# A change to a kernel

A Trainium2 kernel in raw Bass. Each change is traced through the code before it is run; then its result is given, and at the end why.

## The inputs

From the reference program:

~~~python
kernel_name = 'mk_adaln_d1_jaxref_r8_d2fa8e'
~~~

The reference program's inputs, by name, type and shape:

~~~text
L0_attn_x: float32 [2, 512, 256]
L0_attn_w_qkv: float32 [256, 768]
L0_attn_w_o: float32 [256, 256]
L0_attn_dw1: float32 [256, 1, 4, 128]
L0_attn_qkw: float32 [1, 4, 128, 4, 16]
L0_attn_dd_w: float32 [256, 1, 64]
L0_ffn_router_w: float32 [256, 8]
L0_ffn_gate_w: float32 [8, 256, 256]
L0_ffn_up_w: float32 [8, 256, 256]
L0_ffn_down_w: float32 [8, 256, 256]
L0_ffn_shared_gate_w: float32 [256, 256]
L0_ffn_shared_up_w: float32 [256, 256]
L0_ffn_shared_down_w: float32 [256, 256]
L0_c: float32 [2, 256]
L0_wmod: float32 [256, 1536]
~~~

## The kernel

This version passes the check below. Parts that the changes do not touch are left out, as marked.

~~~python
import concourse.bass as bass
from concourse import mybir
from contextlib import ExitStack, contextmanager
P = 128
F32 = mybir.dt.float32
BF16 = mybir.dt.bfloat16
ALU = mybir.AluOpType
ACT = mybir.ActivationFunctionType
AX = mybir.AxisListType
MASKED = 1e30
class Done:
    def __init__(self, sem):
        self.sem, self.base, self.n = sem, 0, 0
    def mark(self, ins, by=1):
        ins.then_inc(self.sem, by)
        self.n += by
        return self.base + self.n
    def now(self):
        return self.base + self.n
    def enter(self, var, per):
        saved = (self.base, self.n)
        self.base, self.n = self.base + self.n + var * per, 0
        return saved
    def leave(self, saved, times, per):
        assert self.n == per, (self.n, per)
        self.base, self.n = saved[0], saved[1] + times * per
def adaln_layer(nc, x, w_qkv, w_oT, dw1, qkw, dd_w, router_w, gate_w, up_w, down_w,
                shared_gate, shared_up, shared_down, cT, wmod, slots_in, slots_out, out):
    BT, D = x.shape
    B = cT.shape[1]
    T = BT // B
    NT = BT // P
    TI = T // P
    KT = D // P
    C, _, M4 = qkw.shape
# ... lines 36 to 39 left out
    E = router_w.shape[1]
    F = gate_w.shape[2]
    NSLOT = slots_in.shape[0] // P
# ... lines 43 to 49 left out
    with ExitStack() as ctx:
        def sb(name, shape, dt=F32):
            return ctx.enter_context(nc.sbuf_tensor(name, shape, dt))
        def sem(name):
            return ctx.enter_context(nc.semaphore(name))
        bank = [ctx.enter_context(nc.psum_tensor(f"bank{i}", [P, 512], F32)) for i in range(8)]
# ... lines 56 to 60 left out
        ones = sb("ones", [P, P])
# ... lines 62 to 64 left out
        rstd = sb("rstd", [P, NT])
# ... lines 66 to 68 left out
        dw1_s = early[:, KT * 3 * D:].rearrange("p (k n) -> p k n", k=KT)
        qkw_s = sb("qkw_s", [P, C, M4])
# ... lines 71 to 74 left out
        W = sb("W", [P, NT, C * M4])
        DD = sb("DD", [P, NT, 64])
# ... lines 77 to 82 left out
        V = part(NT, D)
# ... lines 84 to 104 left out
        X = sb("X", [P, 4, T])
# ... lines 106 to 109 left out
        hT = sb("hT", [P, 2, KT, P])
# ... lines 111 to 122 left out
        gl = late[:, 0:1024].rearrange("p (a n) -> p a n", a=2)
        gh = late[:, 1024:2048].rearrange("p (a c t) -> p a c t", a=2, c=C)
# ... lines 125 to 133 left out
        zeros = stackv[:, 3 * 1024:3 * 1024 + D]
        RING = 4
        slot_x = sq.rearrange("p (r d) -> p r d", r=RING)
        slot_y = PT[:, :, :].rearrange("p a (b d) -> p (a b) d", d=D)
        slot_xT = O[:, 0:2, :].rearrange("p s (k t) -> p s k t", k=KT)
# ... lines 139 to 148 stand in the diff
        tiles_of = sb("tiles_of", [P, 3, E])
        ecmp = sb("ecmp", [P, NSLOT * E])
        slot_e = sb("slot_e", [P, NSLOT])
        slot_expert = sb("slot_expert", [P, NSLOT], mybir.dt.int32)
        row_f = sb("row_f", [P, NT])
        row_of = sb("row_of", [P, NT], mybir.dt.uint32)
        d_x, d_c, d_wm, d_w, d_out = (sem(n) for n in ("d_x", "d_c", "d_wm", "d_w", "d_out"))
        d_zero, d_gu, d_shared, d_scatter = sem("d_zero"), sem("d_gu"), sem("d_shared"), sem("d_scatter")
        d_slot = [sem(f"d_slot{i}") for i in range(RING)]
        d_y = [sem(f"d_y{i}") for i in range(RING)]
        d_back = [sem(f"d_back{i}") for i in range(NT)]
        dve_done, pool_done = sem("dve_done"), sem("pool_done")
        dve_step, pe_step, pool_step = sem("dve_step"), sem("pe_step"), sem("pool_step")
        pool_ready, ones_ready = sem("pool_ready"), sem("ones_ready")
        c_exp, c_ready, mod_mm, mod_copied = (sem(n) for n in ("c_exp", "c_ready", "mod_mm", "mod_copied"))
# ... lines 164 to 170 stand in the diff
        rows_ready, w2_ready, pair_ready, vw_ready = sem("rows_ready"), sem("w2_ready"), sem("pair_ready"), sem("vw_ready")
        own_read, sums_clear, term_ready, rsum_ready, w1r_ready, rd_ready, hk_added = (
            sem(n) for n in ("own_read", "sums_clear", "term_ready", "rsum_ready", "w1r_ready", "rd_ready", "hk_added"))
        logit_mm, logit_read, prod_ready = sem("logit_mm"), sem("logit_read"), sem("prod_ready")
        exp_done, hp_added = sem("exp_done"), sem("hp_added")
        pt_mm, pt_ready, pv_mm = sem("pt_mm"), sem("pt_ready"), sem("pv_mm")
        hp_mm, hp_ready, hv_mm = sem("hp_mm"), sem("hp_ready"), sem("hv_mm")
        o_ready, oT_mm, oT_ready, ao_mm, x1_ready = (sem(n) for n in ("o_ready", "oT_mm", "oT_ready", "ao_mm", "x1_ready"))
        n2_ready, m2_ready = sem("n2_ready"), sem("m2_ready")
        h2_ready, h2_mm, h2_T, r_mm, r_max = (sem(n) for n in ("h2_ready", "h2_mm", "h2_T", "r_mm", "r_max"))
        half_ready, one_ready, rank_mm, rows_scaled, route_ready, slot_known = (
            sem(n) for n in ("half_ready", "one_ready", "rank_mm", "rows_scaled", "route_ready", "slot_known"))
        xT_mm, xT_ready, y_ready, zeros_ready = sem("xT_mm"), sem("xT_ready"), sem("y_ready"), sem("zeros_ready")
        gu_mm, th_ready, hm_ready, hmT_mm, hmT_ready, dn_mm, dn_read, out_ready = (
            sem(n) for n in ("gu_mm", "th_ready", "hm_ready", "hmT_mm", "hmT_ready", "dn_mm", "dn_read", "out_ready"))
        C_LOGIT, C_PT, C_HP, C_ONE, C_E, C_X1 = 16, 8, 8, 1, 2, 1
# ... lines 187 to 194 left out
        def counted(done, loop, times, per):
            with loop as var:
                saved = done.enter(var, per)
                yield var
                done.leave(saved, times, per)
        def run_groups(fori, step, lag):
            for k in range(lag):
                step(0, k, False)
            with fori(0, G - 1) as g:
                for k in range(lag, STEPS + lag):
# ... lines 205 to 210 stand in the diff
            shape[axis] = n
            return a.broadcast_to(shape)
        def weight(b, t, c, r, head):
            flat = W[:, :, :].rearrange("p t w -> p (t w)")
            return flat[:, bass.ds(b * (TI * C * M4) + head + (t * C * M4 + c * M4 + r * N), 1)]
        def weights_of(tile):
            return W[:, bass.ds(tile, 1), :].rearrange("p a (c i n) -> p (a c) i n", c=C, i=4)
# ... lines 218 to 225 left out
        def run_experts(fori, step):
            for j in range(-NT, LAG):
                step(0, j, False)
            with fori(0, NSLOT // RING - 1) as i:
# ... lines 230 to 237 left out
        def _(sp):
# ... lines 239 to 244 left out
            sp.dma_start(dw1_s[:, :, :], dw1.rearrange("(k p) n -> p k n", p=P)).then_inc(d_w, 16)
            sp.dma_start(qkw_s[:, :, :], qkw.rearrange("c k m -> k c m")).then_inc(d_w, 16)
# ... lines 247 to 252 left out
            sp.dma_start(slots_in.rearrange("(a p) d -> p a d", p=P), bc(zeros, 1, NSLOT)).then_inc(d_zero, 16)
# ... lines 254 to 258 left out
            sp.wait_ge(hk_mm, B * 8)
            sp.wait_ge(hk_copied, B * 8)
# ... lines 261 to 263 left out
            sp.wait_ge(pair_ready, B * G * 2 * TI + C_ONE)
            load_expert(shared_s, shared_gate, shared_up, shared_down, d_shared)
            for r in range(RING):
                sp.sem_inc(d_y[r], 16)
            with sp.Fori(0, NSLOT // RING) as i:
# ... lines 269 to 276 left out
        def _(pool):
# ... lines 278 to 281 left out
            for m in (ident, ident_b):
                pool.affine_select(out=m[:, :], in_=m[:, :], compare_op=ALU.not_equal, fill=1.0,
                                   base=0, pattern=[[-1, P]], channel_multiplier=1)
            pool.affine_select(out=mask_b[:, :], in_=mask_b[:, :], compare_op=ALU.is_ge, fill=MASKED,
# ... lines 286 to 291 stand in the diff
                               base=-1, pattern=[[1, P]], channel_multiplier=-1)
            pool.affine_select(out=below[:, :, :], in_=below[:, :, :], compare_op=ALU.is_ge, fill=0.0,
                               base=-1, pattern=[[1, E], [-1, E]], channel_multiplier=0)
            pool.iota(start_of[:, :], pattern=[[P, NT]], base=0, channel_multiplier=0,
                      allow_small_or_imprecise_dtypes=True)
            pool.iota(slot_no[:, :], pattern=[[1, NSLOT]], base=0, channel_multiplier=0,
                      allow_small_or_imprecise_dtypes=True)
            pool.iota(eio[:, :], pattern=[[1, E]], base=0, channel_multiplier=0,
                      allow_small_or_imprecise_dtypes=True).then_inc(pool_ready, 1)
            pool.wait_ge(pool_ready, 1)
            pool.sem_inc(pair_ready, C_ONE)
            pool.sem_inc(vw_ready, C_ONE)
            pool.wait_ge(d_zero, 16)
            pool.wait_ge(proj_copied, NT + C_E)
            with pool.Fori(0, B) as b:
                pool.wait_ge(x1_ready, b * TI + C_X1)
                for t in range(TI):
# ... lines 309 to 313 left out
                    pool.sem_inc(pool_step, 1)
                    pool.tensor_copy(kc[:, :, 0, :], k3)
                    pool.tensor_tensor(kc[:, :, 1, :], k3, bc(DD[:, tile, N:2 * N], 2, HD), ALU.mult).then_inc(k_ready, 1)
                    if t > 0:
                        pool.wait_ge(stack_mm, tile * 5 - 4 + STACKS.index(4))
                    pool.sem_inc(pool_step, 1)
# ... lines 320 to 322 left out
                def copy_rows(g, p, s, after=None):
# ... lines 324 to 330 left out
                    pool.sem_inc(pool_step, 1)
# ... lines 332 to 336 left out
                    if s == 0:
                        pool.sem_inc(pool_step, 1)
# ... lines 339 to 343 left out
                def diagonals(g, p, s):
                    pool.wait_ge(w2_ready, (b * G + g) * 2 + (p + 1))
                    pool.tensor_tensor(DG[:, p, s, :, :, :], bc(bc(ident[:, :], 1, 2), 1, R),
                                       bc(Wk2[:, s, :, 2 * p:2 * p + 2], 3, P), ALU.mult).then_inc(pair_ready, 1)
# ... lines 348 to 351 left out
                def step(g, k, last):
                    def term(k):
                        t, m = at(k)
                        y = YT[t][:, 0:P * (t + 1)]
                        pool.wait_ge(prod_ready, (b * G + g) * STEPS + (k + 1))
                        pool.sem_inc(pool_step, 1)
                        pool.tensor_tensor(y, y, ZT[t][:, 0:P * (t + 1)], ALU.add).then_inc(term_ready, 1)
                    def prepare(k):
                        gk, p = (g, 1) if k % STEPS < 8 else (g + 1, 0)
                        if p == 1 or not last:
                            if k % 2 == 0:
                                copy_rows(gk, p, k % 8 // 2, (b * G + g) * STEPS + (k + P_LAG + 1))
                            else:
                                diagonals(gk, p, k % 8 // 2)
                    if k < STEPS or not last:
                        term(k)
                    if k >= P_LAG and (k - P_LAG < STEPS or not last):
                        prepare(k - P_LAG)
# ... lines 370 to 377 left out
            for t in range(NT):
                pool.wait_ge(m2_ready, t + 1)
                pool.tensor_tensor(rows[:, t, :], rows[:, t, :], mod[:, t // TI, 3 * D:4 * D], ALU.add).then_inc(h2_ready, 1)
            pool.wait_ge(route_ready, 1)
            for t in range(NT):
                pool.wait_ge(rows_scaled, t + 1)
                pool.indirect_dma_start(out=slots_in[:, :], out_offset=bass.IndirectOffsetOnAxis(ap=row_of[:, t:t + 1], axis=0),
# ... lines 385 to 388 left out
            with pool.Fori(0, NSLOT // RING - 1) as i:
# ... lines 390 to 392 left out
            for r in range(RING):
                pool.wait_ge(d_y[r], 16 * (NSLOT // RING + 1))
            for t in range(NT):
                pool.indirect_dma_start(out=back[:, t, :], out_offset=None, in_=slots_out[:, :],
                                        in_offset=bass.IndirectOffsetOnAxis(ap=row_of[:, t:t + 1], axis=0)).then_inc(d_back[t], 16)
        @block.scalar
        def _(act):
            act.sem_inc(pt_ready, C_E)
# ... lines 401 to 406 stand in the diff
                act.wait_ge(var_ready, i + 1)
                act.activation(nw[:, 1, 0:n], nw[:, 0, 0:n], ACT.Sqrt).then_inc(root_ready, 1)
            def modulation(j, b):
                act.wait_ge(mod_mm, j * B + b + 1)
                act.activation(mod[:, b, 512 * j:512 * j + 512], bank[(j * B + b) % 4][:, :], ACT.Copy).then_inc(mod_copied, 1)
# ... lines 412 to 440 stand in the diff
                    modulation(j, b)
            with act.Fori(0, B) as b:
                def stacks_transposed(t):
                    tile, cols = b * TI + t, slice(P * t, P * (t + 1))
                    for i in STACKS:
                        if i != 3:
                            act.wait_ge(stack_mm, tile * 5 + STACKS.index(i) + 1)
                            bk = bank[i][:, :].rearrange("p (a t) -> p a t", t=P)
                            if i == 4:
                                act.activation(QT[:, :, cols], bk[:, 0:2, :], ACT.Copy)
                                ins = act.activation(KTr[:, :, cols], bk[:, 2:4, :], ACT.Copy)
                            else:
                                ins = act.activation({0: QC, 1: QW, 2: KC}[i][:, :, cols], bk, ACT.Copy)
                            ins.then_inc(stack_act, 1)
                def hq(t):
                    for r in range(R):
                        act.wait_ge(hq_mm, b * 8 + (2 * t + r + 1))
                        act.activation(HQ[:, r, TRI[t]:TRI[t + 1]], bank[5 + r][:, 0:P * (t + 1)], ACT.Copy).then_inc(hq_copied, 1)
# ... lines 459 to 464 left out
                def step(g, k, last):
                    base = (b * G + g) * STEPS
                    def product(k):
                        t, m = at(k)
                        if k % 8 == 0:
                            act.wait_ge(w2_ready, (b * G + g) * 2 + (k // 8 + 1))
                        act.wait_ge(logit_read, base + (k - 3 + C_LOGIT))
                        act.activation(YT[t][:, 0:P * (t + 1)], HQ[:, 0, TRI[t]:TRI[t + 1]], ACT.Copy, scale=Wq2[:, t, 0, m:m + 1])
                        act.activation(ZT[t][:, 0:P * (t + 1)], HQ[:, 1, TRI[t]:TRI[t + 1]], ACT.Copy,
                                       scale=Wq2[:, t, 1, m:m + 1]).then_inc(prod_ready, 1)
                    def exponential(k):
                        t, m = at(k)
                        x = XH[m % 2][:, TRI[t]:TRI[t + 1]]
                        act.wait_ge(logit_read, base + (k + 1 + C_LOGIT))
                        act.activation(x, x, ACT.Exp, bias=rowmin[:, t:t + 1], scale=-1.0,
                                       accum_out=rowsum[:, t:t + 1]).then_inc(exp_done, 1)
                    def diagonal(k):
                        t, m = at(k)
                        act.wait_ge(rsum_ready, base + (k + 1))
                        act.activation(RD[:, m % 2 * TI + t, :], ident[:, :], ACT.Copy, scale=rsum[:, t:t + 1]).then_inc(rd_ready, 1)
                    def weights(k):
                        t, m = at(k)
                        head = g * 4 + (m + k // STEPS * 4)
                        w = W[:, :, :].rearrange("p t w -> p (t w)")[:, bass.ds(b * (TI * C * M4) + head + (t * C * M4 + 2 * M4), 2 * N)]
                        act.wait_ge(hp_added, base + (k - 3 + C_HP))
                        act.activation(w1r[:, t, :], w[:, 0:N + 1:N], ACT.Copy, scale=rsum[:, t:t + 1]).then_inc(w1r_ready, 1)
                    def transposed(k):
                        s, m = at(k)
                        act.wait_ge(pt_mm, base + (k + 1 + C_PT))
                        act.wait_ge(pv_mm, base + (k - 1 + C_E))
                        act.wait_ge(hk_added, base + (k - 1 + C_HP))
                        act.activation(PT[:, k % 2, 0:P * (TI - s)], bank[4 + k % 2][:, 0:P * (TI - s)], ACT.Copy).then_inc(pt_ready, 1)
                    if k == 0:
                        product(0)
                        product(1)
                    if k >= 1 and (k - 1 < STEPS or not last):
                        diagonal(k - 1)
                        weights(k - 1)
                    if k >= C_LAG:
                        transposed(k - C_LAG)
                    if k + 2 < STEPS or not last:
                        product(k + 2)
                    if k < STEPS or not last:
                        exponential(k)
# ... lines 509 to 526 left out
            def step(i, j, last):
                def slot_transposed(j):
                    act.wait_ge(xT_mm, i * RING + (j + 1))
                    act.wait_ge(gu_mm, i * RING + (NT + j - 1))
                    act.activation(slot_xT[:, j % 2, :, :], bank[6 + j % 2][:, 0:D].rearrange("p (k t) -> p k t", k=KT), ACT.Copy).then_inc(xT_ready, 1)
                def tanh(j):
                    act.wait_ge(gu_mm, i * RING + (NT + j + 1))
                    act.wait_ge(hm_ready, i * RING + (NT + j - 1 + C_E))
                    act.activation(Y[:, j % 2, 0:F], bank[j % 2][:, 0:F], ACT.Tanh, scale=0.5).then_inc(th_ready, 1)
                def hidden_transposed(j):
                    act.wait_ge(hmT_mm, i * RING + (NT + j + 1 + C_E))
                    act.wait_ge(dn_mm, i * RING + (NT + j - 1 + C_E))
                    act.activation(hT[:, j % 2, :, :], bank[2 + j % 2][:, 0:F].rearrange("p (k t) -> p k t", k=KT), ACT.Copy).then_inc(hmT_ready, 1)
                if j >= 0 and there(j, last):
                    slot_transposed(j)
                if there(j - 2, last):
                    hidden_transposed(j - 2)
                if there(j - 1, last):
                    tanh(j - 1)
            run_experts(act.Fori, step)
        @block.vector
        def _(dve):
            done = Done(dve_done)
            def wait(v):
                dve.wait_ge(dve_done, v)
            dve.sem_inc(logit_read, C_LOGIT)
            dve.sem_inc(hp_added, C_HP)
            dve.sem_inc(hk_added, C_HP)
            dve.sem_inc(own_read, C_E)
            dve.sem_inc(x1_ready, C_X1)
            dve.sem_inc(hm_ready, C_E)
            dve.sem_inc(dn_read, C_E)
            dve.memset(ones[:, :], 1.0).then_inc(ones_ready, 1)
            dve.wait_ge(ones_ready, 1)
            dve.wait_ge(c_exp, 1)
            wait(done.mark(dve.tensor_scalar(c_e[:, 1, :], c_e[:, 0, :], 1.0, None, ALU.add)))
            wait(done.mark(dve.reciprocal(c_e[:, 2, :], c_e[:, 1, :])))
            wait(done.mark(dve.tensor_tensor(c_e[:, 0, :], c_e[:, 2, :], c_s[:, :], ALU.mult)))
# ... lines 565 to 567 left out
            def variances(v):
# ... lines 569 to 572 left out
                dve.tensor_scalar(nw[:, 0, 0:NT], mean_var[:, :, 1], LN_EPS, None, ALU.add).then_inc(var_ready, 1)
            def rsqrt(i, n, r):
                dve.wait_ge(root_ready, i + 1)
                wait(done.mark(dve.reciprocal(r, nw[:, 1, 0:n])))
                wait(done.mark(dve.tensor_tensor(nw[:, 2, 0:n], r, r, ALU.mult)))
                wait(done.mark(dve.tensor_tensor(nw[:, 2, 0:n], nw[:, 2, 0:n], nw[:, 0, 0:n], ALU.mult)))
                wait(done.mark(dve.tensor_scalar(nw[:, 2, 0:n], nw[:, 2, 0:n], -0.5, 1.5, ALU.mult, ALU.add)))
                wait(done.mark(dve.tensor_tensor(r, r, nw[:, 2, 0:n], ALU.mult)))
# ... lines 581 to 584 left out
            rsqrt(0, NT, rstd[:, :])
            dve.wait_ge(mod_copied, B)
            wait(done.mark(dve.tensor_scalar(mod[:, :, D:2 * D], mod[:, :, D:2 * D], 1.0, None, ALU.add)))
            def gates(b):
                part = lambda o: mod[:, bass.ds(b, 1), o * D:(o + 1) * D].rearrange("p b d -> p (b d)")
                wait(done.mark(dve.tensor_scalar(part(4), part(4), 1.0, None, ALU.add)))
                for i, o in enumerate((2, 5)):
# ... lines 592 to 594 left out
                    wait(done.mark(dve.tensor_scalar(low, gate, 0.0, None, ALU.is_lt)))
                    done.mark(dve.scalar_tensor_tensor(up, gate, 0.25, up, ALU.max, ALU.mult))
                    wait(done.mark(dve.scalar_tensor_tensor(low, gate, -0.25, low, ALU.min, ALU.mult)))
                    wait(done.mark(dve.tensor_tensor(gate, up, low, ALU.add)))
            def modulated(dst, tile, b, scale, shift):
# ... lines 600 to 620 stand in the diff
            wait(done.mark(dve.tensor_reduce(nw[:, 0, :], sq.rearrange("p (a b) -> p a b", b=N), AX.X, ALU.add)))
            dve.tensor_scalar(nw[:, 0, :], nw[:, 0, :], 1.0 / N, RMS_EPS, ALU.mult, ALU.add).then_inc(var_ready, 1)
            rsqrt(1, 64, rrms[:, :])
            w1 = W[:, :, :].rearrange("p t (c i n) -> p (t c) i n", c=C, i=4)[:, :, 0:2, :]
            done.mark(dve.tensor_tensor(w1, w1, bc(rrms[:, :].rearrange("p (a i) -> p a i", i=2), 3, N), ALU.mult))
            for o in (0, 2 * N):
                v = done.mark(dve.tensor_scalar(DD[:, :, o:o + N], DD[:, :, o:o + N], 1.0, None, ALU.add))
# ... lines 628 to 630 left out
            with dve.Fori(0, B) as b:
                saved_b = done.enter(b, PER_B)
# ... lines 633 to 656 left out
                dve.sem_inc(dve_step, 1)
                dve.memset(Hk[:, :, :], 0.0)
                dve.memset(Hp[:, :, :], 0.0).then_inc(sums_clear, 1)
                for t in range(TI):
# ... lines 661 to 663 left out
                    dve.tensor_tensor(VK[:, t, :, 1, :], v3, bc(DD[:, tile, 3 * N:4 * N], 2, HD), ALU.mult).then_inc(vk_ready, 1)
# ... lines 665 to 670 left out
                dve.sem_inc(dve_step, 1)
                def step(g, k, last):
                    base = (b * G + g) * STEPS
                    def logits(k):
# ... lines 675 to 680 left out
                        dve.tensor_tensor_reduce(out=XH[m % 2][:, TRI[t]:TRI[t + 1]], in0=bank[k % 4][:, 0:P * (t + 1)], in1=YT[t][:, 0:P * (t + 1)],
                                                 scale=1.0, scalar=3e38, op0=ALU.add, op1=ALU.min,
# ... lines 683 to 721 left out
                def fori(lo, hi):
                    return counted(done, dve.Fori(lo, hi), hi - lo, 2)
                run_groups(fori, step, V_LAG + 1)
                def combine(t):
# ... lines 726 to 733 left out
                    dve.tensor_tensor(O[:, t, :], bank[6 + p][:, 0:D], O[:, t, :], ALU.add).then_inc(o_ready, 1)
                    dve.tensor_tensor(ou[:, 0, :], ou[:, 0, :], ou[:, 1, :], ALU.add).then_inc(o_ready, 1)
                    dve.wait_ge(o_ready, tile * 3 + 2)
                    dve.tensor_tensor(O[:, t, :], O[:, t, :], ou[:, 0, :], ALU.add).then_inc(o_ready, 1)
                    dve.wait_ge(o_ready, tile * 3 + 3)
                def residual(t):
                    tile, p = b * TI + t, t % 2
                    dve.wait_ge(ao_mm, tile + 1)
                    wait(done.mark(dve.tensor_tensor(ou[:, 0, :], bank[6 + p][:, 0:D], mod[:, b, 2 * D:3 * D], ALU.mult)))
                    dve.tensor_tensor(xs[:, tile, :], xs[:, tile, :], ou[:, 0, :], ALU.add).then_inc(x1_ready, 1)
# ... lines 744 to 747 left out
                dve.wait_ge(own_read, (b + 1) * G * 2 + C_E)
# ... lines 749 to 753 left out
                done.leave(saved_b, B, PER_B)
            dve.wait_ge(x1_ready, NT + C_X1)
            variances(done.now())
            rsqrt(2, NT, rstd[:, :])
            for t in range(NT + 1):
                if t < NT:
                    dve.tensor_scalar(rows[:, t, :], xs[:, t, :], mean_var[:, t, 0:1], rstd[:, t:t + 1], ALU.subtract, ALU.mult).then_inc(n2_ready, 1)
                if t >= 1:
                    dve.wait_ge(n2_ready, t)
                    dve.tensor_tensor(rows[:, t - 1, :], rows[:, t - 1, :], mod[:, (t - 1) // TI, 4 * D:5 * D], ALU.mult).then_inc(m2_ready, 1)
            dve.wait_ge(r_mm, 1)
            wait(done.mark(dve.tensor_copy(rl[:, :, :], bank[2][:, 0:NT * E].rearrange("p (t e) -> p t e", e=E))))
            wait(done.mark(dve.tensor_reduce(rbest[:, :], rl[:, :, :], AX.X, ALU.max)))
            dve.tensor_tensor(rone[:, :, :], rl[:, :, :], bc(rbest[:, :], 2, E), ALU.is_equal).then_inc(r_max, 1)
            dve.wait_ge(r_max, 1)
# ... lines 769 to 799 stand in the diff
                    dve.wait_ge(th_ready, i * RING + (NT + j + 1))
                    wait(done.mark(dve.scalar_tensor_tensor(Y[:, p, 0:F], Y[:, p, 0:F], 1.0, bank[p][:, 0:F], ALU.add, ALU.mult)))
                    dve.wait_ge(hmT_mm, i * RING + (NT + j - 1 + C_E))
                    dve.scalar_tensor_tensor(X[:, p, 0:F], bank[p][:, F:2 * F], 0.5, Y[:, p, 0:F], ALU.mult, ALU.mult).then_inc(hm_ready, 1)
                def output(j):
                    y = bank[4 + j % 2][:, 0:D]
                    dve.wait_ge(dn_mm, i * RING + (NT + j + 1 + C_E))
                    if j < 0:
                        t = NT + j
                        dve.tensor_tensor(ou[:, t % 2, :], y, mod[:, t // TI, 5 * D:6 * D], ALU.mult).then_inc(dn_read, 1)
                        dve.wait_ge(dn_read, t + 1 + C_E)
                        v = done.mark(dve.tensor_tensor(xs[:, t, :], xs[:, t, :], ou[:, t % 2, :], ALU.add))
                        wait(v)
                    else:
                        r = j % RING
                        dve.wait_ge(d_y[r], (i + j // RING + 1) * 16)
# ... lines 816 to 821 stand in the diff
                    output(j - 3)
            def fori(lo, hi):
                return counted(done, dve.Fori(lo, hi), hi - lo, RING)
            run_experts(fori, step)
            for t in range(NT):
# ... lines 827 to 829 left out
                wait(done.mark(dve.tensor_tensor(ou[:, t % 2, :], back[:, t, :], mod[:, t // TI, 5 * D:6 * D], ALU.mult)))
                dve.tensor_tensor(xs[:, t, :], xs[:, t, :], ou[:, t % 2, :], ALU.add).then_inc(out_ready, 1)
        @block.tensor
        def _(pe):
            pe.sem_inc(pt_mm, C_PT)
            pe.sem_inc(pv_mm, C_E)
            pe.sem_inc(hmT_mm, C_E)
            pe.sem_inc(dn_mm, C_E)
            pe.wait_ge(c_ready, 1)
            pe.wait_ge(d_wm, 16 * KT)
            def modulation(j):
                for b in range(B):
                    for k in range(KT):
                        mm = pe.matmul(bank[(j * B + b) % 4][:, :], c_rows[k * B + b], wmod_s[k][:, 512 * j:512 * j + 512], start=(k == 0), stop=(k == KT - 1))
                    mm.then_inc(mod_mm, 1)
            modulation(0)
# ... lines 846 to 868 stand in the diff
                        pe.matmul(bk[0][:, D:2 * D], hT[:, p, k, :], wqkv_s[:, k, 2 * D:3 * D], start=(k == 0), stop=(k == KT - 1))
# ... lines 870 to 881 stand in the diff
            pe.wait_ge(mod_copied, 3 * B)
            with pe.Fori(0, B) as b:
                def stack_transposes(t):
                    tile = b * TI + t
# ... lines 886 to 924 left out
                pe.sem_inc(pe_step, 1)
                def step(g, k, last):
                    base = (b * G + g) * STEPS
                    def logits(k):
                        t, m = at(k)
                        row, p, j = 32 * m, m // 2, m % 2
                        bk = bank[k % 4]
# ... lines 932 to 934 left out
                        pe.sem_inc(pe_step, 1)
# ... lines 936 to 974 left out
                pe.wait_ge(own_read, (b + 1) * G * 2 + C_E)
# ... lines 976 to 1015 left out
            def router(t):
                pe.wait_ge(h2_T, t + 1)
                for k in range(KT):
                    mm = pe.matmul(bank[2][:, t * E:(t + 1) * E], x2T[:, k, P * t:P * (t + 1)], rw_s[:, k, :], start=(k == 0), stop=(k == KT - 1))
                return mm
            for t in range(NT):
                pe.wait_ge(h2_ready, t + 1)
                if t >= 2:
                    pe.wait_ge(h2_T, t - 1)
                for k in range(KT):
                    mm = pe.transpose(bank[t % 2][:, k * P:(k + 1) * P], rows[:, t, k * P:(k + 1) * P], ident[:, :])
                mm.then_inc(h2_mm, 1)
                if t >= 1:
# ... lines 1029 to 1041 stand in the diff
                    r = j % RING
                    if j == 0 and i == 0:
                        pe.wait_ge(slot_known, 1)
                        pe.wait_ge(d_gu, 16 * 3 * E)
                    pe.wait_ge(d_slot[r], (i + j // RING + 1) * 16)
                    pe.wait_ge(xT_ready, i * RING + (j - 1 + C_E))
# ... lines 1048 to 1050 left out
                def expert_of(j):
                    return pe.value_load(slot_expert[0:1, bass.ds(i * RING + j, 1)], min_val=0, max_val=E - 1)
                def gate_up(j):
# ... lines 1054 to 1057 left out
                    else:
                        pe.wait_ge(xT_ready, i * RING + (j + 1 + C_E))
                        src, (w, _) = slot_xT[:, j % 2, :, :], expert_weights(big, expert_of(j))
                    pe.wait_ge(hm_ready, i * RING + (NT + j - 1 + C_E))
                    for c in range(KT):
                        mm = pe.matmul(bank[j % 2][:, :], src[:, c, :], w[:, c, :], start=(c == 0), stop=(c == KT - 1))
                    mm.then_inc(gu_mm, 1)
# ... lines 1065 to 1072 stand in the diff
                def down(j):
                    _, w = expert_weights(shared_s) if j < 0 else expert_weights(big, expert_of(j))
                    pe.wait_ge(hmT_ready, i * RING + (NT + j + 1 + C_E))
                    pe.wait_ge(dn_read, i * RING + (NT + j - 1 + C_E))
                    for c in range(F // P):
                        mm = pe.matmul(bank[4 + j % 2][:, 0:D], hT[:, j % 2, c, :], w[:, c, :], start=(c == 0), stop=(c == KT - 1))
                    mm.then_inc(dn_mm, 1)
                if j >= 0 and there(j, last):
                    slot_transposes(j)
                if there(j - 1, last):
# ... lines 1083 to 1085 left out
                if there(j - 2, last):
                    hidden_transposes(j - 2)
                if there(j - 3, last):
                    down(j - 3)
            run_experts(pe.Fori, step)
# ... lines 1091 to 1129 left out
~~~

## The check

Each version is built for the chip and then run in the instruction-level simulator with its race detector on. The run must end, and the outputs must be finite and agree with the reference within bounds. A version can fail by a data race, a semaphore race, a deadlock, NaN or inf, wrong values, a read of memory that it has not written, or a refusal by the build. The simulator fills memory that was never written with NaN and refuses most reads of bytes that still belong to an earlier tile.

## Change 1, to the kernel above

~~~diff
--- before.py
+++ after.py
@@ -139,10 +139,12 @@
         rl = sb("rl", [P, NT, E])
         rbest = sb("rbest", [P, NT])
         rone = sb("rone", [P, NT, E])
+        rone_b = sb("rone_b", [P, NT, E], BF16)
+        ones_b = sb("ones_b", [P, P], BF16)
         rank = sb("rank", [P, NT, E])
         eio = sb("eio", [P, E])
         rw_s = sb("rw_s", [P, KT, E])
-        before = sb("before", [P, P])
+        before = sb("before", [P, P], BF16)
         start_of = sb("start_of", [P, NT])
         below = sb("below", [P, E, E])
         slot_no = sb("slot_no", [P, NSLOT])
@@ -164,7 +166,7 @@
         var_ready, root_ready = sem("var_ready"), sem("root_ready")
         h_ready, hT_mm, hT_ready = sem("h_ready"), sem("hT_mm"), sem("hT_ready")
         dwh_mm, g_sq, g_arg, g_tanh, g_ready = (sem(n) for n in ("dwh_mm", "g_sq", "g_arg", "g_tanh", "g_ready"))
-        qkv_mm, proj_mm, proj_copied = sem("qkv_mm"), sem("proj_mm"), sem("proj_copied")
+        qkv_mm, proj_mm, proj_copied, qkv_copied = sem("qkv_mm"), sem("proj_mm"), sem("proj_copied"), sem("qkv_copied")
         stack_ready, stack_mm, stack_act, stack_dve = (sem(n) for n in ("stack_ready", "stack_mm", "stack_act", "stack_dve"))
         hq_mm, hk_mm, hq_copied, hk_copied = sem("hq_mm"), sem("hk_mm"), sem("hq_copied"), sem("hk_copied")
         k_ready, vk_ready = sem("k_ready"), sem("vk_ready")
@@ -205,6 +207,14 @@
                     step(g, k, False)
             for k in range(lag, STEPS + lag):
                 step(G - 1, k, True)
+        def run_tiles(fori, step, lag):
+            for t in range(lag):
+                step(0, t, False)
+            with fori(0, B - 1) as b:
+                for t in range(lag, TI + lag):
+                    step(b, t, False)
+            for t in range(lag, TI + lag):
+                step(B - 1, t, True)
         def bc(ap, axis, n):
             a = ap.unsqueeze(axis)
             shape = list(a.shape)
@@ -286,6 +296,7 @@
                                base=0, pattern=[[-1, P]], channel_multiplier=1)
             pool.memset(zeros, 0.0).then_inc(zeros_ready, 1)
             pool.memset(before[:, :], 1.0)
+            pool.memset(ones_b[:, :], 1.0)
             pool.memset(below[:, :, :], 1.0).then_inc(pool_done, 1)
             pool.wait_ge(pool_done, 2)
             pool.affine_select(out=before[:, :], in_=before[:, :], compare_op=ALU.is_ge, fill=0.0,
@@ -401,6 +412,7 @@
             act.sem_inc(hmT_ready, C_E)
             act.sem_inc(xT_ready, C_E)
             act.sem_inc(proj_copied, C_E)
+            act.sem_inc(qkv_copied, C_E)
             act.wait_ge(d_c, 16)
             act.activation(c_e[:, 0, :], c_s[:, :], ACT.Exp, scale=-1.0).then_inc(c_exp, 1)
             def root(i, n):
@@ -412,29 +424,39 @@
             modulation(0, 0)
             root(0, NT)
             modulation(0, 1)
-            with act.Fori(0, B) as b:
-                def transposed(t):
+            def step(b, t, last):
+                def h_transposed(t):
                     act.wait_ge(hT_mm, b * TI + t + 1)
-                    if t >= 2:
-                        act.wait_ge(qkv_mm, b * TI + t - 1)
                     act.activation(hT[:, t % 2, :, :], bank[4 * (t % 2)][:, 0:D].rearrange("p (k t) -> p k t", k=KT), ACT.Copy).then_inc(hT_ready, 1)
-                transposed(0)
-                for t in range(TI):
-                    tile, p = b * TI + t, t % 2
-                    bk = bank[4 * p:4 * p + 4]
-                    act.wait_ge(dwh_mm, tile + 1)
-                    act.activation(gl[:, p, :], bk[2][:, :], ACT.Square).then_inc(g_sq, 1)
-                    act.wait_ge(g_arg, tile + 1)
-                    act.activation(gl[:, p, :], gl[:, p, :], ACT.Tanh, scale=0.7978845608028654).then_inc(g_tanh, 1)
+                def square(t):
+                    act.wait_ge(dwh_mm, b * TI + t + 1)
+                    act.activation(gl[:, t % 2, :], bank[4 * (t % 2) + 2][:, :], ACT.Square).then_inc(g_sq, 1)
+                def tanh(t):
+                    act.wait_ge(g_arg, b * TI + t + 1)
+                    act.activation(gl[:, t % 2, :], gl[:, t % 2, :], ACT.Tanh, scale=0.7978845608028654).then_inc(g_tanh, 1)
+                def qkv(t):
+                    tile, bk = b * TI + t, bank[4 * (t % 2):4 * (t % 2) + 4]
                     act.wait_ge(qkv_mm, tile + 1)
                     act.activation(QK[:, tile, 0:D], bk[1][:, 0:D], ACT.Copy, scale=QSCALE)
-                    if t + 1 < TI:
-                        transposed(t + 1)
                     act.activation(QK[:, tile, D:2 * D], bk[1][:, D:2 * D], ACT.Copy)
-                    act.activation(V[:, tile, :], bk[0][:, D:2 * D], ACT.Copy)
+                    act.activation(V[:, tile, :], bk[0][:, D:2 * D], ACT.Copy).then_inc(qkv_copied, 1)
+                def compositions(t):
+                    tile, bk = b * TI + t, bank[4 * (t % 2) + 3]
                     act.wait_ge(proj_mm, tile + 1)
-                    act.activation(DD[:, tile, :], bk[3][:, D:D + 64], ACT.Tanh)
-                    act.activation(W[:, tile, :], bk[3][:, 0:D], ACT.Copy, scale=0.5).then_inc(proj_copied, 1)
+                    act.activation(DD[:, tile, :], bk[:, D:D + 64], ACT.Tanh)
+                    act.activation(W[:, tile, :], bk[:, 0:D], ACT.Copy, scale=0.5).then_inc(proj_copied, 1)
+                before_it = 1 <= t and (t - 1 < TI or not last)
+                if before_it:
+                    square(t - 1)
+                if t < TI or not last:
+                    h_transposed(t)
+                if before_it:
+                    tanh(t - 1)
+                if t >= 2:
+                    compositions(t - 2)
+                if before_it:
+                    qkv(t - 1)
+            run_tiles(act.Fori, step, 2)
             root(1, 64)
             for j in (1, 2):
                 for b in range(B):
@@ -600,21 +622,21 @@
                 wait(done.mark(dve.tensor_scalar(dst, xs[:, tile, :], mean_var[:, tile, 0:1], rstd[:, bass.ds(tile, 1)], ALU.subtract, ALU.mult)))
                 wait(done.mark(dve.tensor_tensor(dst, dst, mod[:, b, scale * D:(scale + 1) * D], ALU.mult)))
                 return dve.tensor_tensor(dst, dst, mod[:, b, shift * D:(shift + 1) * D], ALU.add)
-            PER = 3 * TI
-            with dve.Fori(0, B) as b:
-                saved = done.enter(b, PER)
-                modulated(h[:, 0, :], b * TI, b, 1, 0).then_inc(h_ready, 1)
-                for t in range(TI):
-                    tile, p = b * TI + t, t % 2
+            def step(b, t, last):
+                if t < TI or not last:
+                    if t >= 2:
+                        dve.wait_ge(hT_mm, b * TI + t - 1)
+                        dve.sem_inc(dve_step, 1)
+                    modulated(h[:, t % 2, :], b * TI + t, b + t // TI, 1, 0).then_inc(h_ready, 1)
+                if t >= 1:
+                    tile, p = b * TI + (t - 1), (t - 1) % 2
                     pre = bank[4 * p + 2]
-                    if t + 1 < TI:
-                        modulated(h[:, 1 - p, :], tile + 1, b, 1, 0).then_inc(h_ready, 1)
                     dve.wait_ge(g_sq, tile + 1)
                     wait(done.mark(dve.tensor_scalar(gl[:, p, :], gl[:, p, :], 0.044715, 1.0, ALU.mult, ALU.add)))
                     dve.tensor_tensor(gl[:, p, :], pre[:, :], gl[:, p, :], ALU.mult).then_inc(g_arg, 1)
                     dve.wait_ge(g_tanh, tile + 1)
                     dve.scalar_tensor_tensor(gh[:, p, :, :].rearrange("p c t -> p (c t)"), gl[:, p, :], 1.0, pre[:, :], ALU.add, ALU.mult).then_inc(g_ready, 1)
-                done.leave(saved, B, PER)
+            run_tiles(lambda lo, hi: counted(done, dve.Fori(lo, hi), hi - lo, 3 * TI), step, 1)
             dve.wait_ge(proj_copied, NT + C_E)
             w1 = W[:, :, :].rearrange("p t (c i n) -> p (t c) (i n)", c=C, i=4)[:, :, 0:2 * N]
             wait(done.mark(dve.tensor_tensor(sq.rearrange("p (a b) -> p a b", b=2 * N), w1, w1, ALU.mult)))
@@ -769,31 +791,32 @@
             wait(done.mark(dve.tensor_scalar(rl[:, :, :], bc(eio[:, :], 1, NT), -float(E), None, ALU.add)))
             wait(done.mark(dve.tensor_tensor(rone[:, :, :], rone[:, :, :], rl[:, :, :], ALU.mult)))
             wait(done.mark(dve.tensor_reduce(rstd[:, :], rone[:, :, :], AX.X, ALU.min)))
-            dve.tensor_tensor(rone[:, :, :], rl[:, :, :], bc(rstd[:, :], 2, E), ALU.is_equal).then_inc(one_ready, 1)
-            dve.wait_ge(one_ready, 1)
+            dve.tensor_tensor(rone_b[:, :, :], rl[:, :, :], bc(rstd[:, :], 2, E), ALU.is_equal).then_inc(one_ready, 1)
+            wait(done.mark(dve.tensor_tensor(rone[:, :, :], rl[:, :, :], bc(rstd[:, :], 2, E), ALU.is_equal)))
             dve.wait_ge(half_ready, 1)
             wait(done.mark(dve.tensor_scalar(rbest[:, :], rbest[:, :], 0.5, 0.5, ALU.mult, ALU.add)))
             for t in range(NT):
                 dve.tensor_scalar(rows[:, t, :], rows[:, t, :], rbest[:, t:t + 1], None, ALU.mult).then_inc(rows_scaled, 1)
-            dve.wait_ge(rank_mm, 1)
-            cnt = bank[3][:, NT * E:(NT + 1) * E]
-            need = ecmp[:, 0:NT * E].rearrange("p (e j) -> p e j", j=NT)
-            wait(done.mark(dve.tensor_copy(rank[:, 0, :], cnt)))
-            wait(done.mark(dve.tensor_tensor(need, bc(rank[:, 0, :], 2, NT), bc(start_of[:, :], 1, E), ALU.is_gt)))
-            wait(done.mark(dve.tensor_reduce(tiles_of[:, 0, :], need, AX.X, ALU.add)))
-            prior = ecmp[:, 0:E * E].rearrange("p (e f) -> p e f", f=E)
-            wait(done.mark(dve.tensor_tensor(prior, bc(tiles_of[:, 0, :], 1, E), below[:, :, :], ALU.mult)))
-            wait(done.mark(dve.tensor_reduce(tiles_of[:, 1, :], prior, AX.X, ALU.add)))
-            v = done.mark(dve.tensor_tensor(tiles_of[:, 2, :], tiles_of[:, 0, :], tiles_of[:, 1, :], ALU.add))
-            wait(done.mark(dve.scalar_tensor_tensor(rank[:, :, :], bc(tiles_of[:, 1, :], 1, NT), float(P),
-                                                    bank[3][:, 0:NT * E].rearrange("p (t e) -> p t e", e=E), ALU.mult, ALU.add)))
-            wait(done.mark(dve.tensor_tensor(rank[:, :, :], rank[:, :, :], rone[:, :, :], ALU.mult)))
-            wait(done.mark(dve.tensor_reduce(row_f[:, :], rank[:, :, :], AX.X, ALU.add)))
-            dve.tensor_copy(row_of[:, :], row_f[:, :]).then_inc(route_ready, 1)
-            ended = ecmp[:, :].rearrange("p (s e) -> p s e", e=E)
-            wait(done.mark(dve.tensor_tensor(ended, bc(tiles_of[:, 2, :], 1, NSLOT), bc(slot_no[:, :], 2, E), ALU.is_le)))
-            wait(done.mark(dve.tensor_reduce(slot_e[:, :], ended, AX.X, ALU.add)))
-            dve.tensor_scalar(slot_expert[:, :], slot_e[:, :], float(E - 1), None, ALU.min).then_inc(slot_known, 1)
+            def slots():
+                dve.wait_ge(rank_mm, 1)
+                cnt = bank[7][:, NT * E:(NT + 1) * E]
+                need = ecmp[:, 0:NT * E].rearrange("p (e j) -> p e j", j=NT)
+                wait(done.mark(dve.tensor_copy(rank[:, 0, :], cnt)))
+                wait(done.mark(dve.tensor_tensor(need, bc(rank[:, 0, :], 2, NT), bc(start_of[:, :], 1, E), ALU.is_gt)))
+                wait(done.mark(dve.tensor_reduce(tiles_of[:, 0, :], need, AX.X, ALU.add)))
+                prior = ecmp[:, 0:E * E].rearrange("p (e f) -> p e f", f=E)
+                wait(done.mark(dve.tensor_tensor(prior, bc(tiles_of[:, 0, :], 1, E), below[:, :, :], ALU.mult)))
+                wait(done.mark(dve.tensor_reduce(tiles_of[:, 1, :], prior, AX.X, ALU.add)))
+                v = done.mark(dve.tensor_tensor(tiles_of[:, 2, :], tiles_of[:, 0, :], tiles_of[:, 1, :], ALU.add))
+                wait(done.mark(dve.scalar_tensor_tensor(rank[:, :, :], bc(tiles_of[:, 1, :], 1, NT), float(P),
+                                                        bank[7][:, 0:NT * E].rearrange("p (t e) -> p t e", e=E), ALU.mult, ALU.add)))
+                wait(done.mark(dve.tensor_tensor(rank[:, :, :], rank[:, :, :], rone[:, :, :], ALU.mult)))
+                wait(done.mark(dve.tensor_reduce(row_f[:, :], rank[:, :, :], AX.X, ALU.add)))
+                dve.tensor_copy(row_of[:, :], row_f[:, :]).then_inc(route_ready, 1)
+                ended = ecmp[:, :].rearrange("p (s e) -> p s e", e=E)
+                wait(done.mark(dve.tensor_tensor(ended, bc(tiles_of[:, 2, :], 1, NSLOT), bc(slot_no[:, :], 2, E), ALU.is_le)))
+                wait(done.mark(dve.tensor_reduce(slot_e[:, :], ended, AX.X, ALU.add)))
+                dve.tensor_scalar(slot_expert[:, :], slot_e[:, :], float(E - 1), None, ALU.min).then_inc(slot_known, 1)
             def step(i, j, last):
                 def hidden(j):
                     p = j % 2
@@ -816,6 +839,8 @@
                         dve.tensor_copy(slot_y[:, r, :], y).then_inc(dn_read, 1)
                         dve.wait_ge(dn_read, i * RING + (NT + j + 1 + C_E))
                         dve.sem_inc(y_ready, 1)
+                if j == -NT + 3:
+                    slots()
                 if there(j - 1, last):
                     hidden(j - 1)
                 if there(j - 3, last):
@@ -846,23 +871,25 @@
             pe.wait_ge(pool_ready, 1)
             pe.wait_ge(d_w, 16 * 8)
             pe.wait_ge(mod_copied, B)
-            with pe.Fori(0, B) as b:
+            def step(b, t, last):
                 def h_transposes(t):
                     tile, p = b * TI + t, t % 2
                     pe.wait_ge(h_ready, tile + 1)
-                    pe.wait_ge(proj_copied, tile - 1 + C_E)
+                    pe.wait_ge(qkv_copied, tile - 1 + C_E)
                     for k in range(KT):
                         mm = pe.transpose(bank[4 * p][:, k * P:(k + 1) * P], h[:, p, k * P:(k + 1) * P], ident[:, :])
                     mm.then_inc(hT_mm, 1)
-                h_transposes(0)
-                for t in range(TI):
-                    tile, p = b * TI + t, t % 2
-                    bk = bank[4 * p:4 * p + 4]
-                    pe.wait_ge(hT_ready, tile + 1)
+                def hidden(t):
+                    p = t % 2
+                    pe.wait_ge(hT_ready, b * TI + t + 1)
                     for c in range(C):
                         for k in range(KT):
-                            mm = pe.matmul(bk[2][:, c * P:(c + 1) * P], dw1_s[:, k, c * P:(c + 1) * P], hT[:, p, k, :], start=(k == 0), stop=(k == KT - 1))
+                            mm = pe.matmul(bank[4 * p + 2][:, c * P:(c + 1) * P], dw1_s[:, k, c * P:(c + 1) * P], hT[:, p, k, :], start=(k == 0), stop=(k == KT - 1))
                     mm.then_inc(dwh_mm, 1)
+                def qkv(t):
+                    p = t % 2
+                    bk = bank[4 * p:4 * p + 4]
+                    pe.wait_ge(proj_copied, b * TI + (t - 1 + C_E))
                     for k in range(KT):
                         pe.matmul(bk[1][:, :], hT[:, p, k, :], wqkv_s[:, k, 0:2 * D], start=(k == 0), stop=(k == KT - 1))
                     for k in range(KT):
@@ -870,12 +897,22 @@
                     for k in range(KT):
                         mm = pe.matmul(bk[3][:, D:D + 64], hT[:, p, k, :], ddw_s[:, k, :], start=(k == 0), stop=(k == KT - 1))
                     mm.then_inc(qkv_mm, 1)
-                    if t + 1 < TI:
-                        h_transposes(t + 1)
-                    pe.wait_ge(g_ready, tile + 1)
+                def compositions(t):
+                    p = t % 2
+                    pe.wait_ge(g_ready, b * TI + t + 1)
                     for c in range(C):
-                        mm = pe.matmul(bk[3][:, c * M4:(c + 1) * M4], gh[:, p, c, :], qkw_s[:, c, :], start=True, stop=True)
+                        mm = pe.matmul(bank[4 * p + 3][:, c * M4:(c + 1) * M4], gh[:, p, c, :], qkw_s[:, c, :], start=True, stop=True)
                     mm.then_inc(proj_mm, 1)
+                before_it = 1 <= t and (t - 1 < TI or not last)
+                if before_it:
+                    hidden(t - 1)
+                if t >= 2:
+                    compositions(t - 2)
+                if t < TI or not last:
+                    h_transposes(t)
+                if before_it:
+                    qkv(t - 1)
+            run_tiles(pe.Fori, step, 2)
             modulation(1)
             modulation(2)
             pe.wait_ge(proj_copied, NT + C_E)
@@ -1029,13 +1066,13 @@
                     router(t - 1)
             router(NT - 1).then_inc(r_mm, 1)
             def routing():
-                flat = rone[:, :, :].rearrange("p t e -> p (t e)")
+                flat = rone_b[:, :, :].rearrange("p t e -> p (t e)")
                 pe.wait_ge(one_ready, 1)
-                pe.matmul(bank[3][:, 0:NT * E], before[:, :], flat, start=True, stop=False, skip_group_check=True)
+                pe.matmul(bank[7][:, 0:NT * E], before[:, :], flat, start=True, stop=False, skip_group_check=True)
                 for d in range(1, NT):
-                    pe.matmul(bank[3][:, d * E:NT * E], ones[:, :], flat[:, 0:(NT - d) * E], start=False, stop=(d == NT - 1), skip_group_check=True)
+                    pe.matmul(bank[7][:, d * E:NT * E], ones_b[:, :], flat[:, 0:(NT - d) * E], start=False, stop=(d == NT - 1), skip_group_check=True)
                 for t in range(NT):
-                    mm = pe.matmul(bank[3][:, NT * E:(NT + 1) * E], ones[:, :], flat[:, t * E:(t + 1) * E], start=False, stop=(t == NT - 1), skip_group_check=True)
+                    mm = pe.matmul(bank[7][:, NT * E:(NT + 1) * E], ones_b[:, :], flat[:, t * E:(t + 1) * E], start=False, stop=(t == NT - 1), skip_group_check=True)
                 mm.then_inc(rank_mm, 1)
             def step(i, j, last):
                 def slot_transposes(j):
@@ -1065,8 +1102,6 @@
                 def hidden_transposes(j):
                     pe.wait_ge(hm_ready, i * RING + (NT + j + 1 + C_E))
                     pe.wait_ge(hmT_ready, i * RING + (NT + j - 1 + C_E))
-                    if j == -NT + 1:
-                        pe.wait_ge(route_ready, 1)
                     for c in range(KT):
                         mm = pe.transpose(bank[2 + j % 2][:, c * P:(c + 1) * P], X[:, j % 2, c * P:(c + 1) * P], ident[:, :])
                     mm.then_inc(hmT_mm, 1)
~~~

### Trace

1. The hunks in order.
   - SBUF: adds `rone_b` and `ones_b` in BF16; `before` becomes BF16.
   - Semaphores: adds `qkv_copied`.
   - Helper `run_tiles`: peels `lag` steps, loops B-1 trips, then runs a tail with `last=True`.
   - Pool: memset of `ones_b`.
   - ACT: pre-increments `qkv_copied`. The tile loop becomes square(t-1), h_transposed(t), tanh(t-1), compositions(t-2), qkv(t-1).
   - DVE: `h` production runs one tile ahead across b, with a wait on `hT_mm` from t=2. The count is 3*TI per trip.
   - DVE routing: `rone_b` is written before `rone`. The slot arithmetic moves into `slots()` at step j=-NT+3 and reads bank 7.
   - PE: the tile loop becomes hidden(t-1), compositions(t-2), h_transposes(t), qkv(t-1). The bank waits are split between `qkv_copied` and `proj_copied`.
   - PE routing: bank 3 becomes bank 7 with BF16 operands. The `route_ready` wait in `hidden_transposes` is removed.

2. Sizes. `gl` is 2 x 512 and holds C*P columns, so C=4. `rsqrt(1, 64)` covers NT*C*2 values, so NT=8. ACT issues only `modulation(0, 0)` and `modulation(0, 1)` before the tile loop, while DVE and PE wait for `mod_copied` >= B, so B=2 and TI=4. `bk[1][:, :]` takes 2*D columns, so D=256. Tiles with p=0 use banks 0-3 and tiles with p=1 use banks 4-7.

3. Trips of `run_tiles` on PE, lag 2. Peeled: hT(0); then hidden(0), hT(1), qkv(0). Loop b=0, t=2..5: hidden 1..4, compositions 0..3, hT 2..5, qkv 1..4. Tail b=1: t=2 and t=3 give hidden 5 and 6, compositions 4 and 5, hT 6 and 7, qkv 5 and 6. Tail t=4: hidden 7, compositions 6, qkv 7. Tail t=5: compositions 7. Every tile appears once, and ACT covers the same set.

4. DVE count. Each `modulated` marks twice and each GELU part once. The loop trip t=1..4 makes 4*3=12 marks, and `leave` asserts 12. At t=4, `b + t // TI` selects mod row 1, which is right for tile 4. The count closes.

5. Is `h[:, 1, :]` overwritten early at tail t=1 (tile 5), where the `hT_mm` wait is skipped? The preceding DVE step waited `g_sq` >= 4. That follows `dwh_mm` 4, which follows `hT_ready` 4, which follows `hT_mm` 4. Tile 3's transposes are therefore over.

6. ACT lost `act.wait_ge(qkv_mm, ...)` before writing `hT`. In step t-1 ACT's own qkv(t-2) waits `qkv_mm` >= tile-1, and that precedes h_transposed(t). The slot is free.

7. PE banks inside the pipeline, tile u.
   - Bank 4p: `qkv_copied` >= u-1+2 means the copies of u-2 are done.
   - Bank 4p+1: the same wait covers it, since it comes before qkv(u).
   - Bank 4p+2: hidden(u) comes after compositions(u-2), which waited `g_ready`.
   - Bank 4p+3: qkv(u) waits `proj_copied` >= u-1+2, so compositions of u-2 have been copied.
   - `gh` and `gl`: DVE and ACT reach tile u only through `dwh_mm` u+1, issued after compositions(u-2). The Trainium skill's TensorE page says MATMULs complete in program order.

   In the steady state these all close.

8. Deadlock in the pipeline. PE compositions(t-2) needs `g_ready`, hence tanh(t-2), from ACT step t-1. That tanh follows h_transposed(t-1), fed by PE step t-1. PE qkv(t-1) needs the ACT compositions(t-3) of step t-1, fed by PE step t-1. No dependence points forward, so there is no cycle.

9. Leaving the pipeline. After `run_tiles(pe.Fori, step, 2)` PE runs `modulation(1)`, whose body holds only matmuls and `mm.then_inc(mod_mm, 1)`. Its banks are `(j * B + b) % 4`: for j=1, b=0 bank 2 and b=1 bank 3. For j=2 they are banks 0 and 1. `pe.wait_ge(proj_copied, NT + C_E)` comes only after both. Banks 0-3 last held tile 6. Are all reads of tile 6 ordered before these writes?
   - Bank 2: compositions(6) waited `g_ready` >= 7, after the DVE reads; `g_sq` precedes those. Ordered.
   - Banks 0 and 1: ACT qkv(6) is in ACT tail step t=3, before square(7) and tanh(7). PE compositions(7) waited `g_ready` >= 8, which follows tanh(7). Ordered.
   - Bank 3: the reader is ACT compositions(6), `act.activation(DD[:, tile, :], bk[:, D:D + 64], ACT.Tanh)` and the `W` copy. It runs in ACT tail step t=4.

10. Bank 3 in detail. ACT tail step t=4 issues square(7), tanh(7), compositions(6), qkv(7). PE's latest knowledge of ACT before modulation(1) comes from two waits. qkv(7) waits `proj_copied` >= 4+(3-1+2)=8, which less the pre-increment 2 means six copies, tiles 0..5. compositions(7) waits `g_ready` >= 8, which follows `g_tanh` 8, and tanh(7) is issued before compositions(6). Neither covers the reads of tile 6. `modulation(1)` with b=1 then writes all 512 columns of bank 3 with no further wait.

11. Did the old order close this? There, tile 6's `W` copy preceded tile 7's Square on ACT, so `g_ready` 8 implied that `proj_copied` had counted tile 6. Moving tanh(t-1) ahead of compositions(t-2) removes that chain. The PSUM page of the Trainium skill says a TensorE write and a ScalarE read in one bank and quadrant at once are a collision, and the write also replaces unread W or DD values. In typical timing, ACT's two short reads may finish while DVE makes `gh` for tile 7, but no semaphore states it.

12. Routing. `rone_b` holds 0 and 1, exact in BF16, and both operands of each matmul are BF16 with fp32 sums. `ones_b` and `before` are complete before `pool_ready`, which PE waited for. Bank 7's earlier readers precede `one_ready`. Its next writer, `slot_transposes(1)`, follows the `slot_known` wait at j=0, itself after DVE's reads of bank 7.

13. `slots()` at j=-5 runs once, in the peeled part. The line that calls `routing()` is left out. The old `route_ready` wait sat at hidden_transposes(-7), PE step -5, so routing comes earlier than that. gate_up(-6) needs only `hm_ready` 3, i.e. one real increment, given at DVE step -7. No deadlock appears here. Net SBUF growth is about 128 bytes before padding.

14. Weighing. The pipeline interior, counts and routing close. The one fault is at the exit: PE `modulation(1)`, b=1, writes bank 3 with nothing ordering it after ACT's reads of tile 6's DD and W. A happens-before detector should report this on any schedule, even where timing keeps the values right. The forecast is a data race on bank 3.

Verdict before the run: it fails with a data race (chance of passing: 10 in 100).

### Result

The version failed with a data race.

~~~text
PsumBankConflict: PSUM bank conflict (core 0): PE WRITE(bank3) and the earlier Activation READ(bank3) both use PSUM bank 3, partitions 0-31, and nothing orders them: the earlier instruction is Activation instruction #63 and engine PE is only synchronized with Activation instructions through #61.
Prior Instruction I-1234 : ACT Activation out=[dt.float32@W_set+1536:[[2048, 128], [1, 256]]] in=[dt.float32@bank3_set:[[512, 128], [1, 256]], 0, 0.5, 0] func=ActivationFunctionType.Copy  update:S[proj_copied]++1
Current Instruction I-4863 :  PE Matmult out=[dt.float32@bank3_set:[[512, 128], [1, 512]]] in=[dt.float32@QC_set+512:[[2048, 128], [1, 512]], dt.float32@Y_set+384:[[1024, 128], [1, 128]]] start_tensor_calc=True stop_tensor_calc=False tile_size=(128, 128) tile_position=(0, 0) 
~~~

## Trying a fix

Steps 10 and 11 found this: Activation #63, the `W` copy of tile 6, reads bank 3, while PE is synchronized only through #61, `tanh(7)`. `modulation(1)` with b=1 then writes the bank. PE must first see `proj_copied` count tile 6: seven copies plus `C_E`, or 9.

~~~diff
--- before.py
+++ after.py
@@ -914,4 +914,5 @@
                     qkv(t - 1)
             run_tiles(pe.Fori, step, 2)
+            pe.wait_ge(proj_copied, NT - 1 + C_E)
             modulation(1)
             modulation(2)
~~~

The ninth increment rides on tile 6's `W` copy, and ACT issues the `DD` read before it, so both reads precede the write. The tenth comes later from the same engine, so the wait has no semaphore race. ACT needs only matmuls already issued for `compositions(6)`, so no cycle forms. No space is added. The remaining risk is a fault hidden behind this one, likely in the moved routing, whose call is left out. Chance of passing: 85 in 100.

The patched version passed the check.

The run confirms that the wait orders `modulation(1)` after tile 6's reads; the patched version was not run on a chip. It cures the fault. The `modulation(1)` group for b=0, on bank 2, now waits too, which gives up a possible overlap; a wait between the two groups would also do. "ACT needs only matmuls" is too narrow: `tanh(7)` comes first and needs DVE's `g_arg`, which needs no later PE work.

## Why change 1 failed

The PSUM page of the Trainium skill asks for a semaphore wherever two engines use one bank and quadrant. Before the change ACT's program order let another wait serve: tile 6's `W` copy stood ahead of tile 7's `Square`, so PE's `g_ready` wait for tile 7 covered the copy too.

On a chip an overlap would collide or overwrite unread values; whether timing brings the overlap is not run.

The trace in hindsight. The forecast of a data race on bank 3 was right. Steps 9 to 11 decided it.

Step 12 on bank 7's earlier readers and step 13 on where `routing()` is called rested on left-out lines. The patched version keeps the bank 7 routing and the moved `slots()`, and it passes in the simulator. That settles the ordering and the fit for the check.

To carry over. When a software pipeline reorders one engine's work so that a later tile's signal is issued before an earlier tile's last read of a bank or buffer, recount what each remaining wait covers, for each bank or buffer that is reused, inside the pipeline and at its exit.
